# A change to a kernel

A Trainium2 kernel in raw Bass. Each change is traced through the code before it is run; then its result is given, and at the end why.

## The inputs

From the reference program:

~~~python
kernel_name = 'mk_conv_preact_d2_conv_nchw32_f63137'
_drawn_inputs = setup_inputs
def setup_inputs(seed: int = 0):
    np.random.seed(seed)
    _w = jnp.asarray
    def _rec_inputs():
        import jax
        import jax.numpy as jnp
        _gk = jax.random.key(seed)
        x = 7.22e-05 + 1 * jax.random.normal(jax.random.fold_in(_gk, 1), (4, 32, 256, 256), jnp.float32)
        return x
    x = _rec_inputs()
    def _L0_conv_setup():
        import jax, jax.numpy as jnp
        import numpy as np
        PI = np.pi
        EPS_A = 0.0001
        def _frft_1d(x, a):
            a = jnp.clip(a, EPS_A, 2.0 - EPS_A)
            N = x.shape[-1]
            x = jnp.fft.ifftshift(x, axes=-1)
            alpha = a * PI / 2.0
            tan_a2 = jnp.tan(a * PI / 4.0)
            sin_a = jnp.sin(alpha)
            n = jnp.arange(N, dtype=jnp.float32) - N // 2
            c1 = jnp.exp(-1j * PI * n ** 2 * tan_a2 / N)
            c2 = jnp.exp(-1j * PI * n ** 2 / (N * sin_a))
            y = jnp.fft.ifft(jnp.fft.fft(x * c1, axis=-1) * c2, axis=-1)
            y = y * c1 / jnp.sqrt(jnp.abs(sin_a) + 1e-12)
            return jnp.fft.fftshift(y, axes=-1)
        def _frft2d(x, ax, ay):
            y = _frft_1d(x, ay)
            y = jnp.swapaxes(_frft_1d(jnp.swapaxes(y, -1, -2), ax), -1, -2)
            return y
        key = jax.random.key(seed)
        kx, = jax.random.split(key, 1)
        B, C, H, W = (4, 32, 256, 256)
        x = jax.random.normal(kx, (B, C, H, W), dtype=jnp.float32)
        alpha = jnp.float32(0.5)
        w = jnp.zeros((C, 2 * C), dtype=jnp.float32)
        w = w.at[jnp.arange(C), jnp.arange(C)].set(1.0)
        return {'x': x, 'alpha': alpha, 'w': w}
    _L0_conv_all = _L0_conv_setup()
    _L0_conv_in = {k: v for k, v in _L0_conv_all.items() if k in ('alpha', 'w', )}
    del _L0_conv_all
    def _L1_conv_setup():
        import jax, jax.numpy as jnp
        import numpy as np
        key = jax.random.key(seed)
        k1, k2 = jax.random.split(key)
        x = jax.random.normal(k1, (8, 32, 252, 252), dtype=jnp.float32)
        weight = jax.random.normal(k2, (32, 32, 5, 5), dtype=jnp.float32)
        return {'x': x, 'weight': weight}
    _L1_conv_all = _L1_conv_setup()
    _L1_conv_in = {k: v for k, v in _L1_conv_all.items() if k in ('weight', )}
    del _L1_conv_all
    return {
        "x": x,
        "L0_conv_alpha": _L0_conv_in["alpha"],
        "L0_conv_w": _L0_conv_in["w"],
        "L1_conv_weight": _L1_conv_in["weight"],
    }
def setup_inputs(seed=0):
    import zlib
    import numpy as np
    out = dict(_drawn_inputs(seed))
    spreads = {}
    factors = {}
    for name, (base, spread) in spreads.items():
        noise = np.random.default_rng([zlib.crc32(name.encode()), seed]).standard_normal(out[name].shape)
        drawn = base * np.exp(spread * noise) if base else spread * noise
        out[name] = jnp.asarray(drawn.astype(out[name].dtype))
    for name, factor in factors.items():
        out[name] = (out[name] * factor).astype(out[name].dtype)
    return out
~~~

## The kernel

This version passes the check below. Parts that the changes do not touch are left out, as marked.

~~~python
from contextlib import ExitStack
import numpy as np
import concourse.bass as bass
from concourse import mybir
P = 128
F32 = mybir.dt.float32
F16 = mybir.dt.float16
I32 = mybir.dt.int32
ALU = mybir.AluOpType
ACT = mybir.ActivationFunctionType
AX_X = mybir.AxisListType.X
PI = float(np.float32(np.pi))
PI_LOW = float(np.pi - np.float64(np.float32(np.pi)))
HALF_PI = float(np.float32(np.pi / 2))
HALF_PI_LOW = float(np.pi / 2 - np.float64(np.float32(np.pi / 2)))
TWO_PI_A = 6.28125
TWO_PI_B = float(np.float32(2 * np.pi - TWO_PI_A))
TWO_PI_C = float(np.float32(2 * np.pi - TWO_PI_A - np.float64(np.float32(2 * np.pi - TWO_PI_A))))
ROUND = 12582912.0
X_SCALE = 64.0
G_SCALE = 4096.0
W_SCALE = 128.0
EPS = 1e-5
def frft_conv_kernel(nc, x, alpha, grid_sq, dft_cos, dft_sin, mix_w, conv_w, tap, quad_mean, out, x1_dram):
    B, C, H, W = x.shape
    Q = P // C
    NPAIR = C // 2
    NB = H // P
    EW, OW = W // 2 + 1, W // 2 - 1
    NBLK = H // Q + 1
    NUNIT = NBLK // 2 + 1
    HALF = NUNIT // 2
    ROWS = (HALF * 2 * Q, HALF * 2 * Q + Q)
    RMAX = ROWS[1]
    EXT = H + 4
    WP = W + 4
    KT = 5
    NOUT = H // Q // 2
    AHEAD = 3
    LINKS1 = 10
    LINKS2 = 15
    CB = 5
    assert P == Q * C and NB == 2 and NBLK == 65 and NUNIT == 33 and NOUT == 2 * HALF
    with ExitStack() as ctx:
        def sb(name, shape, dt=F32):
            return ctx.enter_context(nc.sbuf_tensor(name, shape, dt))
        psum = ctx.enter_context(nc.psum_tensor("psum", [P, 8, 512], F32))
        arena = sb("arena", [P, 8 * RMAX * C // 2])
        Zflat = arena[:, :].bitcast(F16).rearrange("p (l n) -> p l n", l=8)
        Z = arena[:, :].bitcast(F16).rearrange("p (t k r c) -> p t k r c", t=2, k=4, c=C)
# ... lines 51 to 73 left out
        sq = sb("sq", [P, 2, 2, 2, W])
# ... lines 75 to 91 left out
        names = """primed consts_in first_in0 first_in1 parts_done gcol_hi gcol_lo gcol_ready setup_p setup_v setup_a setup_mm g_ready mid_in link raw_in0 raw_in1 norm_own norm_done raw_n raw_hi raw_lo
            s1_mm s1_free z_hi zmid_in s2_mm y_free odd_done sq_done sum_done r_done d_done rec_done u_done at_done
            sgn_done ang_done mix_mm x1_done st2_done res_in0 res_in1 res_in2 res_in3 x1_out0 x1_out1 x1_out2 x1_out3
            st_in0 st_in1 st1_done st1_v st1_p st1_a gn2_v gn2_p gn2_a w_in w_ready link1 link2
            xc_in xc_more_in xc_pad xc_n xc_extra xc_dif xc_hi xc_lo cv_mm cv_part cv_free cv_out0 cv_out1""".split()
        S = {n: ctx.enter_context(nc.semaphore(n)) for n in names}
# ... lines 98 to 108 left out
        def rows_of(s, n):
            return psum[:, 2 * s:2 * s + 2, :].rearrange("p j (i r) -> p (j i) r", i=2)[:, :, 0:n]
        PRIME = {"raw_n": 2, "raw_lo": 2, "s1_free": 4, "y_free": 2, "cv_free": 2, "cv_part": 2, "cv_out0": 64, "cv_out1": 64,
                 "st1_done": 2, "xc_lo": 1, "w_ready": 1, "x1_out0": 16, "x1_out1": 16, "x1_out2": 16, "x1_out3": 16}
        def wait(eng, name, n):
            eng.wait_ge(S[name], n + PRIME.get(name, 0))
        class Pair:
            def __init__(self, p, j, c, k):
                self.p, self.j, self.c, self.k = p, j, c, k
        def walk(eng, step, n, start, ahead):
            for u, pair in ((0, Pair(0, 0, 0, 0)), (1, None), (2, Pair(1, 1, 0, 0))):
                start(u)
                step(u, u, pair)
            with eng.Fori(0, 3) as i:
                for q in range(4):
                    step(4 * i + (q + 3), (q + 3) % 4,
                         Pair(4 * i + (q + 2), q % 2, 2 * i + (1 + q // 2), (1 + q // 2) % 2))
            for u in range(15, n + 3):
                ahead(u - 15)
                step(u, u % 4, {HALF - 1: Pair(HALF - 2, 0, HALF // 2 - 1, 1), HALF + 1: Pair(HALF - 1, 1, HALF // 2 - 1, 1)}.get(u))
        class Half:
            def __init__(self, b, h, conv, stats):
                self.b, self.h, self.conv, self.stats = b, h, conv, stats
                self.n = HALF + h
                self.first = b * NUNIT + HALF * h
                self.pairs = (b * 2 + h) * NPAIR
                self.chans = (b * 2 + h) * C
                self.rows = ROWS[h]
            def has(self, v):
                return not isinstance(v, int) or 0 <= v < self.n
            def blocks(self, v):
                return 1 if isinstance(v, int) and v == HALF else 2
            def next_chunk(self, pair, j):
                if pair is None or not self.conv or pair.j != j or (self.h and isinstance(pair.c, int) and pair.c == HALF // 2 - 1):
                    return None
                return pair.c + (HALF // 2 * self.h + 1)
            def ended(self, u, pair):
                if not self.conv:
                    return None
                if pair is not None and pair.j == 0 and not (isinstance(u, int) and u == 0):
                    return pair.c + (HALF // 2 * self.h - 1)
                return HALF // 2 * self.h + HALF // 2 - 1 if isinstance(u, int) and u == HALF + 2 else None
            def stat(self, u):
                p = u - 3
                if not self.stats or self.h or (isinstance(p, int) and not 0 <= p < HALF):
                    return None
                return p
        def batches(eng, half, last_conv):
            def batch(b, conv, stats):
                half(Half(b, 0, conv, stats))
                half(Half(b, 1, conv, stats))
            batch(0, False, True)
            with eng.Fori(1, B - 1) as b:
                batch(b, True, True)
            batch(B - 1, True, False)
            last_conv()
        def after(hf):
            if hf.h == 0:
                return Half(hf.b, 1, hf.conv, hf.stats)
            return Half(hf.b + 1, 0, True, True) if hf.stats else None
        GCOL = ((0, 0, EW), (3 * EW, 1, OW))
        def gcol_part(j):
            base, first, n = GCOL[j]
            part = parts[:, j, :].rearrange("p (i n) -> p i n", i=2)[:, :, first:first + n]
            return (part, *(Gcol[:, t, base + n:base + 3 * n].rearrange("p (i n) -> p i n", i=2) for t in range(2)))
        def minus_im(j):
            base, _, n = GCOL[j]
            return [Gcol[:, t, base:base + n] for t in range(2)]
        def four_channels(k):
            return trf[:, 2 * k:2 * k + 2].rearrange("p s b i w -> p (s b) (i w)")
        block = ctx.enter_context(nc.Block())
        @block.sync
        def _(sp):
# ... lines 182 to 189 left out
            def load_stats(b, p):
                wait(sp, "st1_done", b * C + 2 * p)
                for k in range(2):
                    sp.dma_start(stat_in[:, k, :], x_stat[bass.ds(b, 1), :, bass.ds(2 * p + k, 1), :]
                                 .rearrange("b p c n -> (b p) (c n)")).then_inc(st_in[k], 16)
            def load_raw(hf, g, k, free=False):
                if not free:
                    wait(sp, "raw_n", hf.pairs + g - 1)
                sp.dma_start(raw[:, k, :, :, :], x_rows[bass.ds(hf.b, 1), :, bass.ds(2 * g, 2), :, :]
                             .rearrange("b p c k w -> (b p) c k w")).then_inc(raw_in[k], 16)
# ... lines 200 to 206 left out
            for r, (t, im) in enumerate(((0, 0), (0, 0), (1, 0), (0, 1), (0, 1), (1, 1))):
                first = neg_mid[0:1, t, :] if im else Grow[0:1, t, 1, 0, 1:1 + EW]
                second = Grow[0:1, t, 1, 0 if im else 1, 1:1 + EW]
                sp.dma_start(Gmid[r:r + 1, 0:EW], first).then_inc(S["mid_in"], 16)
                sp.dma_start(Gmid[r:r + 1, EW:2 * EW], second).then_inc(S["mid_in"], 16)
            def load_res(hf, u, s):
                b, h = hf.b, hf.h
                per = 9 if s == 0 else 8
                wait(sp, f"x1_out{s}", b * (16 * per) + 64 * h + 4 * (u - s))
                for q in range(Q):
# ... lines 217 to 219 left out
                    elif isinstance(u, int) and u == HALF:
                        r = [H - 1, H - 2, H - 3, 2][q]
                        rows = x[bass.ds(b, 1), :, r:r + 1, :]
                    else:
                        rows = x[bass.ds(b, 1), :, bass.ds(row, 2, step=4), :]
                    sp.dma_start(res[C * q:C * q + C, s, 0:hf.blocks(u), :], rows.rearrange("b c r w -> (b c) r w"))\
                      .then_inc(res_in[s], 16)
            def load_chunk(cb, e, buf=x1t, ring=1):
                wait(sp, "xc_lo", cb * HALF + e + (1 - ring))
                sp.dma_start(buf[:, 0:CB, 1:1 + W], x1_dram[bass.ds(cb, 1), :, bass.ds(4 * e, CB), :]
                             .rearrange("b p j w -> (b p) j w")).then_inc(S["xc_in" if buf is x1t else "xc_more_in"], 16)
            def store_out(cb, c, k):
                wait(sp, "cv_free", cb * NOUT + 2 * c + (k + 1))
                for q in range(Q):
                    sp.dma_start(out[bass.ds(cb, 1), :, bass.ds(16 * c + (4 * k + q), 2, step=8), :]
                                 .rearrange("b c r w -> (b c) r w"), outs[C * q:C * q + C, k, :, :])\
                      .then_inc(cv_out[k], 16)
            def load_weights(cb):
                sp.wait_ge(S["u_done"], (cb + 1) * NUNIT)
                sp.dma_start(convw_raw[:, 0:2], conv_w).then_inc(S["w_in"], 16)
            def start_conv(cb):
                for s in range(4):
                    wait(sp, f"x1_out{s}", (cb + 1) * (16 * (9 if s == 0 else 8)))
                load_chunk(cb, 0)
            def pre(hf):
                load_raw(hf, 1, 1)
                load_raw(hf, 0, 0, free=True)
            def ahead(hf, k):
                if hf and k in (1, 2):
                    load_raw(hf, k + 1, k - 1)
            def half(hf):
# ... lines 251 to 263 left out
                def step(u, s, pair):
                    e = hf.next_chunk(pair, 0)
                    if e is not None:
                        load_chunk(b - 1, e)
                    if hf.stat(u) is not None:
                        load_stats(b + 1, u - 3)
                    if hf.has(u - 1) and not (isinstance(u, int) and u == 1):
                        load_res(hf, u - 1, (s + 3) % 4)
                    if hf.has(u - 3):
                        v, t, m = u - 3, (s + 1) % 4, hf.blocks(u - 3)
                        sp.wait_ge(S["x1_done"], hf.first + v + 1)
                        sp.dma_start(x1_dram[bass.ds(b, 1), :, bass.ds(2 * v + 2 * HALF * hf.h, m), :]
                                     .rearrange("b p j w -> (b p) j w"), res[:, t, 0:m, :]).then_inc(x1_out[t], 16)
                    c = hf.ended(u, pair)
                    if c is not None:
                        for k in range(2):
                            store_out(b - 1, c, k)
# ... lines 281 to 302 left out
        def _(pool):
# ... lines 304 to 309 left out
            for j in range(2):
                part, hi, lo = gcol_part(j)
                ins = nc.gpsimd.tensor_tensor(lo, part, hi, ALU.subtract)
            ins.then_inc(S["gcol_lo"], 1)
            def pair_lo(hf, g, k):
                pool.wait_ge(S["raw_hi"], hf.pairs + g + 1)
                nc.gpsimd.tensor_tensor(split[:, k, 1], fold[:, k % 2], split[:, k, 0], ALU.subtract)\
                    .then_inc(S["raw_lo"], 1)
            def ahead(hf, k):
                if hf and k < 2:
                    pair_lo(hf, k, k)
            def chunk_differences(cb, e, buf=x1t):
                pool.wait_ge(S["xc_n"], cb * HALF + e + 1)
                nc.gpsimd.tensor_tensor(buf[:, 5, :], buf[:, 2, :], buf[:, 3, :], ALU.subtract)\
                    .then_inc(S["xc_extra"], 1)
                nc.gpsimd.tensor_tensor(buf[:, 0, :], buf[:, 0, :], buf[:, 1, :], ALU.subtract)
                pool.wait_ge(S["xc_extra"], cb * HALF + e + 1)
                nc.gpsimd.tensor_tensor(buf[:, 2:5:2, :], buf[:, 2:5:2, :], buf[:, 1:4:2, :], ALU.subtract)\
                    .then_inc(S["xc_dif"], 1)
            def chunk_lo(cb, e, k, buf=x1t):
                pool.wait_ge(S["xc_hi"], cb * HALF + e + 1)
                nc.gpsimd.tensor_tensor(conv_in[:, k, 1], buf[:, :, :], conv_in[:, k, 0], ALU.subtract)\
                    .then_inc(S["xc_lo"], 1)
            def half(hf):
# ... lines 334 to 341 left out
                def step(u, s, pair):
                    if hf.has(u):
                        n = hf.blocks(u)
                        pool.wait_ge(S["sq_done"], hf.first + u + 1)
                        nc.gpsimd.tensor_tensor(sq[:, s % 2, 0, 0:n], sq[:, s % 2, 0, 0:n], sq[:, s % 2, 1, 0:n], ALU.add)\
                            .then_inc(S["sum_done"], 1)
                    if hf.has(u - 1):
                        v, t, m = u - 1, (s + 3) % 4, hf.blocks(u - 1)
                        pool.wait_ge(S["rec_done"], hf.first + v + 1)
                        nc.gpsimd.tensor_tensor(ang[:, t, 0:m], trf[:, t, 0:m, 0, :], sq[:, t % 2, 0, 0:m], ALU.mult)\
                            .then_inc(S["u_done"], 1)
                    if hf.has(u):
                        pool.wait_ge(S["r_done"], hf.first + u + 1)
                        nc.gpsimd.tensor_tensor(sq[:, s % 2, 0, 0:n], sq[:, s % 2, 1, 0:n], mag[:, s, 0:n], ALU.add)\
                            .then_inc(S["d_done"], 1)
                    e = hf.next_chunk(pair, 0)
                    if e is not None:
                        chunk_differences(hf.b - 1, e)
                    e = hf.next_chunk(pair, 1)
                    if e is not None:
                        chunk_lo(hf.b - 1, e, 1 - pair.k)
                walk(pool, step, hf.n, lambda k: None, lambda k: ahead(after(hf), k))
            def last():
                chunk_differences(B - 1, 0)
                chunk_lo(B - 1, 0, 0)
                chunk_differences(B - 1, 1, x1t_more)
                with pool.Fori(0, HALF // 2 - 1) as i:
                    chunk_lo(B - 1, 2 * i + 1, 1, x1t_more)
                    chunk_differences(B - 1, 2 * i + 2, x1t)
                    chunk_lo(B - 1, 2 * i + 2, 0, x1t)
                    chunk_differences(B - 1, 2 * i + 3, x1t_more)
                chunk_lo(B - 1, HALF - 1, 1, x1t_more)
# ... lines 374 to 377 left out
        def _(act):
            A = nc.scalar
            act.wait_ge(S["setup_v"], 1)
            A.activation(grid[:, 0, :], grid[:, 1, :], ACT.Sin).then_inc(S["setup_a"], 1)
            act.wait_ge(S["setup_v"], 2)
            A.activation(grid[:, 1, :], grid[:, 1, :], ACT.Sin).then_inc(S["setup_a"], 1)
            act.wait_ge(S["parts_done"], 1)
            for j in range(2):
                part, hi, lo = gcol_part(j)
                ins = A.copy(hi, part)
            ins.then_inc(S["gcol_hi"], 1)
            act.wait_ge(S["gcol_lo"], 1)
            for j in range(2):
                _, hi, lo = gcol_part(j)
# ... lines 392 to 394 left out
            def root_of_variance1(b):
                act.wait_ge(S["st1_v"], b * 3 + 3)
                A.activation(gn1[:, 3, :], gn1[:, 1, :], ACT.Sqrt).then_inc(S["st1_a"], 1)
            def root_of_variance2(cb):
                act.wait_ge(S["gn2_v"], cb * 4 + 3)
                A.activation(gn2[:, 5:6], gn2[:, 4:5], ACT.Sqrt).then_inc(S["gn2_a"], 1)
            def pair_hi(hf, g, k):
                wait(act, "raw_n", hf.pairs + g + 1)
                A.copy(split[:, k, 0], fold[:, k % 2]).then_inc(S["raw_hi"], 1)
            def normalise(hf, g, k):
                act.wait_ge(S["link1"], (hf.b + 1) * LINKS1)
                act.wait_ge(raw_in[k], (hf.pairs + g) * 8 + (16 - 8 * k))
                A.activation(raw[:, k, 1], raw[:, k, 1], ACT.Identity, bias=gn1[:, 5, bass.ds(g, 1)],
                             scale=gn1[:, 4, bass.ds(g, 1)]).then_inc(S["norm_done"], 1)
            def chunk_hi(cb, e, k, buf=x1t):
                act.wait_ge(S["xc_dif"], cb * HALF + e + 1)
                A.copy(conv_in[:, k, 0], buf[:, :, :]).then_inc(S["xc_hi"], 1)
            def rows_out(cb, c, k):
                act.wait_ge(S["cv_mm"], cb * (3 * HALF) + 3 * c + (2 * k + 1))
                wait(act, f"cv_out{k}", cb * (HALF * 64) + c * 64)
                A.activation(outs[:, k, :, :], psum[:, 5 + 2 * k, :].rearrange("p (j w) -> p j w", j=2),
                             ACT.Identity, bias=gn2[:, 8:9], scale=gn2[:, 9:10]).then_inc(S["cv_part"], 1)
            def ahead(hf, k):
                if hf and k == 0:
                    normalise(hf, 0, 0)
                    normalise(hf, 1, 1)
                    pair_hi(hf, 0, 0)
                if hf and k == 1:
                    pair_hi(hf, 1, 1)
                if hf and k == 2:
                    normalise(hf, 2, 0)
            def half(hf):
                def product_hi(c, s):
                    act.wait_ge(S["s1_mm"], hf.chans + c + 1)
                    A.activation(Z[:, 0, :, 0:hf.rows, bass.ds(c, 1)].rearrange("p k r c -> p k (r c)"),
                                 rows_of(s, hf.rows), ACT.Copy, scale=1.0 / G_SCALE).then_inc(S["z_hi"], 1)
                def pair(g, k):
                    for e in range(2):
                        product_hi(2 * g + e, (2 * k + e) % 4)
                    pair_hi(hf, g + AHEAD, (k + AHEAD) % 4)
                    if not isinstance(g, int) or g + AHEAD + 1 < NPAIR:
                        normalise(hf, g + (AHEAD + 1), (k + AHEAD + 1) % 2)
                pair_hi(hf, 2, 2)
                normalise(hf, 3, 1)
                turns = 1 if hf.h == 0 and hf.conv else 0
                for k in range(4 * turns):
                    pair(k, k)
                if turns:
                    root_of_variance2(hf.b - 1)
                with act.Fori(turns, NPAIR // 4 - 1) as i:
                    for k in range(4):
                        pair(4 * i + k, k)
                pair(NPAIR - 4, 0)
                if hf.h == 0 and hf.conv:
                    chunk_hi(hf.b - 1, 0, 0)
                for c in range(C - 2 * AHEAD, C):
                    product_hi(c, c % 4)
                def angle(u, s):
                    if hf.has(u - 2):
                        v, t, m = u - 2, (s + 2) % 4, hf.blocks(u - 2)
                        act.wait_ge(S["u_done"], hf.first + v + 1)
                        A.activation(ang[:, t, 0:m], ang[:, t, 0:m], ACT.Arctan).then_inc(S["at_done"], 1)
                        A.activation(trf[:, t, 0:m, 1, :], trf[:, t, 0:m, 1, :], ACT.Sign).then_inc(S["sgn_done"], 1)
                def roots(u, s):
                    if hf.has(u):
                        n = hf.blocks(u)
                        wait(act, "y_free", hf.first + u + 1)
                        A.activation(sq[:, s % 2, 0, 0:n], trf[:, s, 0:n, 0, :], ACT.Square)
                        A.activation(sq[:, s % 2, 1, 0:n], trf[:, s, 0:n, 1, :], ACT.Square).then_inc(S["sq_done"], 1)
                        act.wait_ge(S["sum_done"], hf.first + u + 1)
                        A.activation(mag[:, s, 0:n], sq[:, s % 2, 0, 0:n], ACT.Sqrt, bias=tiny[:, 0:1])
                        A.activation(sq[:, s % 2, 1, 0:n], trf[:, s, 0:n, 1, :], ACT.Abs).then_inc(S["r_done"], 1)
                def step(u, s, pair):
                    c = hf.ended(u, pair)
                    if c is not None:
                        rows_out(hf.b - 1, c, 1)
                    if hf.has(u):
                        n = hf.blocks(u)
                        act.wait_ge(S["s2_mm"], hf.first + u + 1)
                        k = 2 * (s % 2)
                        A.copy(odd[:, s % 2, 0:n, :], psum[:, k:k + n, 2 * EW:512])
                        A.copy(trf[:, s, 0:n, :, 0:EW:EW - 1], psum[:, k:k + n, 0:2 * EW]
                               .rearrange("p j (i w) -> p j i w", i=2)[:, :, :, 0:EW:EW - 1]).then_inc(S["odd_done"], 1)
                    angle(u, s)
                    e = hf.next_chunk(pair, 1)
                    if e is not None:
                        chunk_hi(hf.b - 1, e, 1 - pair.k)
                    roots(u, s)
                    if pair is not None and hf.conv and pair.j:
                        rows_out(hf.b - 1, pair.c + HALF // 2 * hf.h, 0)
                def start(k):
                    if k == 2 and hf.h == 1 and hf.stats:
                        root_of_variance1(hf.b + 1)
                walk(act, step, hf.n, start, lambda k: ahead(after(hf), k))
            def last():
                root_of_variance2(B - 1)
                chunk_hi(B - 1, 0, 0)
                with act.Fori(0, HALF // 2 - 1) as i:
                    for k in range(2):
                        chunk_hi(B - 1, 2 * i + (k + 1), 1 - k, (x1t_more, x1t)[k])
                        for e in range(2):
                            rows_out(B - 1, 2 * i + k, e)
                chunk_hi(B - 1, HALF - 1, 1, x1t_more)
                for k in range(4):
                    rows_out(B - 1, HALF - 2 + k // 2, k % 2)
            root_of_variance1(0)
            for k in range(4):
                ahead(Half(0, 0, False, True), k)
            batches(act, half, last)
        @block.vector
        def _(dve):
            V = nc.vector
            chain = [0]
            def link(ins):
                chain[0] += 1
                ins.then_inc(S["link"], 1)
                dve.wait_ge(S["link"], chain[0])
            def first_stats(groups):
                for g in groups:
                    dve.wait_ge(first_in[g % 2], 16 * (g // 2) + 16)
                    for c in range(4):
                        V.bn_stats(bst1[:, 4 * g + c, :], four_channels(g % 2)[:, c, :]).then_inc(S["st1_done"], 1)
            V.memset(ones[:, :], 1.0 / P)
            V.memset(tiny[:, :], 2.0 ** -60)
            dve.wait_ge(S["consts_in"], 16 * 7)
            a = sc[:, 1:2]
            link(V.tensor_scalar(a, sc[:, 0:1], float(np.float32(1e-4)), float(np.float32(2.0 - 1e-4)), ALU.max, ALU.min))
            y, z, acc = ang_s[:, 0, :], ang_s[:, 1, :], ang_s[:, 2, :]
            link(V.tensor_scalar(sc[:, 2:3], a, PI, None, ALU.mult))
            link(V.tensor_scalar(y[:, 0:1], sc[:, 2:3], 0.5, None, ALU.mult))
            link(V.tensor_scalar(y[:, 1:2], sc[:, 2:3], 0.25, None, ALU.mult))
            link(V.tensor_scalar(y[:, 2:3], y[:, 1:2], -1.0, HALF_PI, ALU.mult, ALU.add))
            link(V.tensor_scalar(y[:, 2:3], y[:, 2:3], HALF_PI_LOW, None, ALU.add))
            link(V.tensor_scalar(sc[:, 3:4], y[:, 0:1], -1.0, PI, ALU.mult, ALU.add))
            link(V.tensor_scalar(sc[:, 3:4], sc[:, 3:4], PI_LOW, None, ALU.add))
            link(V.tensor_tensor(y[:, 0:1], y[:, 0:1], sc[:, 3:4], ALU.min))
            link(V.tensor_tensor(z, y, y, ALU.mult))
            fact = [-1 / 6, 1 / 120, -1 / 5040, 1 / 362880, -1 / 39916800, 1 / 6227020800, -1 / 1307674368000]
            link(V.tensor_scalar(acc, z, fact[6], fact[5], ALU.mult, ALU.add))
# ... lines 534 to 553 left out
            link(V.tensor_scalar(kk, kk, ROUND, None, ALU.subtract))
            for part in (TWO_PI_A, TWO_PI_B, TWO_PI_C):
                link(V.scalar_tensor_tensor(th, kk, -part, th, ALU.mult, ALU.add))
            V.tensor_scalar(kk, th, 3.1415925, -3.1415925, ALU.min, ALU.max).then_inc(S["setup_v"], 1)
            dve.wait_ge(S["setup_a"], 1)
# ... lines 559 to 614 left out
            def pair_stats(b, p):
                for k in range(2):
                    dve.wait_ge(st_in[k], (b - 1) * (16 * NPAIR) + 16 * p + 16)
                    V.bn_stats(bst1[:, bass.ds(2 * p + k, 1), :].rearrange("p c s -> p (c s)"), stat_in[:, k, :])\
                        .then_inc(S["st1_done"], 1)
            def link1(ins, b, n):
                ins.then_inc(S["link1"], 1)
                dve.wait_ge(S["link1"], b * LINKS1 + n)
            mean, var, w0, w1 = (gn1[:, n, :] for n in range(4))
            def spread1(b):
                dve.wait_ge(S["st1_done"], (b + 1) * C + PRIME["st1_done"])
                V.memset(gn1[:, 2:4, :], 0.0)
                for g in range(NPAIR):
                    ins = V.bn_aggr(mv1[:, g, :], bst1[:, 2 * g:2 * g + 2, :].rearrange("p c s -> p (c s)"))
                ins.then_inc(S["st1_v"], 1)
            def mean1(b):
                dve.wait_ge(S["st1_p"], b * 2 + 1)
                link1(V.tensor_copy(gn1[:, 0:2, :], sums1.rearrange("p (g s) -> p s g", s=2)), b, 1)
                link1(V.tensor_tensor(w0, mv1[:, :, 0], mean, ALU.subtract), b, 2)
                V.tensor_tensor(w0, w0, w0, ALU.mult).then_inc(S["st1_v"], 1)
# ... lines 635 to 652 left out
            def link2(ins, b, n):
                ins.then_inc(S["link2"], 1)
                dve.wait_ge(S["link2"], b * LINKS2 + n)
            def fold_pair(hf, g, k):
# ... lines 657 to 661 left out
                for c in range(2):
                    dve.wait_ge(S["norm_done" if c else "norm_own"], hf.pairs + g + 1)
                    a = raw[:, k, c]
                    V.tensor_tensor(fold[:, k, 0, c, :, 1:P], a[:, :, 1:P], a[:, :, W - 1:P:-1], ALU.add)
# ... lines 666 to 669 left out
            def ahead(hf, k):
                if hf and k in (0, 1, 3):
                    fold_pair(hf, k - k // 3, (0, 1, None, 0)[k])
            def normalise_x1(cb, e, buf=x1t, loads=None):
                dve.wait_ge(S["xc_in" if buf is x1t else "xc_more_in"], (cb * HALF + e + 1 if loads is None else loads) * 16)
                V.tensor_scalar(buf[:, 0:CB, 1:1 + W], buf[:, 0:CB, 1:1 + W], gn2[:, 11:12], gn2[:, 12:13],
                                ALU.mult, ALU.add).then_inc(S["xc_pad"], 1)
                dve.wait_ge(S["xc_pad"], cb * HALF + e + 1)
                V.tensor_copy(buf[:, 0:CB, 0:1], buf[:, 0:CB, 2:3])
                V.tensor_copy(buf[:, 0:CB, W + 1:W + 2], buf[:, 0:CB, W - 1:W])
                V.tensor_copy(buf[:, 0:CB, W + 2:W + 3], buf[:, 0:CB, W - 2:W - 1])
                V.tensor_copy(buf[:, 0:CB, W + 3:W + 4], buf[:, 0:CB, 3:4]).then_inc(S["xc_n"], 1)
            def add_middle(cb, c):
                dve.wait_ge(S["cv_mm"], cb * (3 * HALF) + 3 * c + 2)
                for k in range(2):
                    wait(dve, "cv_part", cb * NOUT + 2 * c + (k + 1))
                    V.scalar_tensor_tensor(outs[:, k], psum[:, 6, :].rearrange("p (j w) -> p j w", j=2), gn2[:, 9:10],
                                           outs[:, k], ALU.mult, ALU.add).then_inc(S["cv_free"], 1)
            def spread2(b):
                dve.wait_ge(S["st2_done"], (b + 1) * NBLK)
                link2(V.tensor_copy(bst2[0:C, 0, :], bst2[0:C, NBLK - 1, :]), b, 1)
                V.memset(gn2[:, 4:8], 0.0)
                V.bn_aggr(gn2[:, 0:2], bst2[:, 0:NBLK - 1, :].rearrange("p j s -> p (j s)")).then_inc(S["gn2_v"], 1)
            def mean2(b):
                dve.wait_ge(S["gn2_p"], b * 3 + 1)
                link2(V.tensor_copy(gn2[:, 2:4], sums2[:, 0:2]), b, 2)
                link2(V.tensor_tensor(gn2[:, 6:7], gn2[:, 0:1], gn2[:, 2:3], ALU.subtract), b, 3)
                V.tensor_tensor(gn2[:, 7:8], gn2[:, 6:7], gn2[:, 6:7], ALU.mult).then_inc(S["gn2_v"], 1)
            def var2(b):
                dve.wait_ge(S["gn2_p"], b * 3 + 2)
                dve.wait_ge(S["gn2_v"], b * 4 + 2)
                V.scalar_tensor_tensor(gn2[:, 4:5], sums2[:, 2:3], EPS, gn2[:, 3:4], ALU.add, ALU.add)\
                    .then_inc(S["gn2_v"], 1)
# ... lines 703 to 716 left out
            def factor2(b):
                dve.wait_ge(S["gn2_p"], b * 3 + 3)
                link2(V.tensor_scalar(gn2[:, 13:14].bitcast(I32), sums2[:, 3:4].bitcast(I32), 0x7F800000, None,
                                      ALU.bitwise_and), b, 12)
                V.tensor_copy(gn2[:, 8:9], gn2[:, 2:3])
                V.tensor_scalar(gn2[:, 9:10], gn2[:, 13:14], 1.0 / (W_SCALE * X_SCALE), None, ALU.mult)
                link2(V.reciprocal(gn2[:, 14:15], gn2[:, 13:14]), b, 13)
                link2(V.tensor_tensor(convw_raw[:, 2], convw_raw[:, 0], convw_raw[:, 1], ALU.add), b, 14)
                V.tensor_scalar(gn2[:, 14:15], gn2[:, 14:15], W_SCALE, None, ALU.mult).then_inc(S["link2"], 1)
            def weights(b):
                dve.wait_ge(S["link2"], (b + 1) * LINKS2)
                V.tensor_scalar(convw[:, 0], convw_raw[:, :, :, :], gn2[:, 14:15], None, ALU.mult)\
                    .then_inc(S["w_ready"], 1)
                wait(dve, "w_ready", b * 2 + 1)
                V.scalar_tensor_tensor(convw[:, 1], convw_raw[:, :, :, :], gn2[:, 14:15], convw[:, 0],
                                       ALU.mult, ALU.subtract).then_inc(S["w_ready"], 1)
            def half(hf):
                b = hf.b
                def product_lo(c, s):
                    dve.wait_ge(S["z_hi"], hf.chans + c + 1)
                    V.scalar_tensor_tensor(Z[:, 1, :, 0:hf.rows, bass.ds(c, 1)].rearrange("p k r c -> p k (r c)"),
                                           rows_of(s, hf.rows), 1.0 / G_SCALE,
                                           Z[:, 0, :, 0:hf.rows, bass.ds(c, 1)].rearrange("p k r c -> p k (r c)"),
                                           ALU.mult, ALU.subtract).then_inc(S["s1_free"], 1)
                def pair(g, k):
                    fold_pair(hf, g + AHEAD, (k + AHEAD) % 2)
                    for e in range(2):
                        product_lo(2 * g + e, (2 * k + e) % 4)
                parts = {1: mean2, 3: var2, 4: scale2, 5: factor2} if hf.h == 0 and hf.conv else {}
                if parts:
                    spread2(b - 1)
                peeled = 7 if parts else 1
                for g in range(peeled):
                    pair(g, g)
                    if g in parts:
                        parts[g](b - 1)
                with dve.Fori(0, (NPAIR - AHEAD - peeled) // 2) as i:
                    for k in range(2):
                        pair(2 * i + (k + peeled), k + peeled)
                if parts:
                    normalise_x1(b - 1, 0)
                    weights(b - 1)
                for c in range(C - 2 * AHEAD, C):
                    product_lo(c, c % 4)
                def step(u, s, pair):
                    c = hf.ended(u, pair)
                    if c is not None:
                        add_middle(b - 1, c)
                    if hf.has(u):
                        n, k = hf.blocks(u), 2 * (s % 2)
                        dve.wait_ge(S["odd_done"], hf.first + u + 1)
                        ev = psum[:, k:k + n, 0:2 * EW].rearrange("p j (i w) -> p j i w", i=2)[:, :, :, 1:EW - 1]
                        od = odd[:, s % 2, 0:n, :].rearrange("p j (i w) -> p j i w", i=2)
                        V.tensor_tensor(trf[:, s, 0:n, :, 1:EW - 1], ev, od, ALU.add)
                        V.tensor_tensor(trf[:, s, 0:n, :, W - 1:EW - 1:-1], ev, od, ALU.subtract).then_inc(S["y_free"], 1)
                    if hf.has(u - 1):
                        v, t, m = u - 1, (s + 3) % 4, hf.blocks(u - 1)
                        d = sq[:, t % 2, 0, 0:m]
                        dve.wait_ge(S["d_done"], hf.first + v + 1)
                        V.reciprocal(d, d).then_inc(S["rec_done"], 1)
                    if hf.has(u - 2):
                        v, t, m = u - 2, (s + 2) % 4, hf.blocks(u - 2)
                        dve.wait_ge(S["sgn_done"], hf.first + v + 1)
                        V.scalar_tensor_tensor(ang[:, t, 0:m], ang[:, t, 0:m], float(np.pi / 4), trf[:, t, 0:m, 1, :],
                                               ALU.subtract, ALU.mult).then_inc(S["ang_done"], 1)
                    if hf.has(u - 3):
                        v, t, m = u - 3, (s + 1) % 4, hf.blocks(u - 3)
                        per = 9 if t == 0 else 8
                        dve.wait_ge(S["mix_mm"], hf.first + v + 1)
                        if isinstance(v, int):
                            dve.wait_ge(res_in[t], b * (64 * per) + 256 * hf.h + 64 * (v // 4 + 1))
                        else:
                            dve.wait_ge(res_in[t], b * (64 * per) + 256 * hf.h + 16 * v + (64 - 16 * t))
                        V.tensor_tensor(res[:, t, 0:m, :], psum[:, 4, 0:256 * m].rearrange("p (j w) -> p j w", j=m),
                                        res[:, t, 0:m, :], ALU.add).then_inc(S["x1_done"], 1)
                        dve.wait_ge(S["x1_done"], hf.first + v + 1)
                        for e in range(m):
                            V.bn_stats(bst2[:, bass.ds(2 * v + (e + 2 * HALF * hf.h), 1), :].rearrange("p c s -> p (c s)"),
                                       res[:, t, e, :]).then_inc(S["st2_done"], 1)
                    if hf.stat(u) is not None:
                        pair_stats(b + 1, u - 3)
                    e = hf.next_chunk(pair, 0)
                    if e is not None:
                        normalise_x1(b - 1, e)
                def start(k):
                    if hf.h == 1 and hf.stats:
                        (spread1, mean1, scale1)[k](b + 1)
                walk(dve, step, hf.n, start, lambda k: ahead(after(hf), k))
            def last():
                for part in (spread2, mean2, var2, scale2, factor2):
                    part(B - 1)
                normalise_x1(B - 1, 0)
                weights(B - 1)
                normalise_x1(B - 1, 1, x1t_more, 1)
                with dve.Fori(0, HALF // 2 - 1) as i:
                    for e, buf, loads in ((0, x1t, (B - 1) * HALF + i + 2), (1, x1t_more, i + 2)):
                        normalise_x1(B - 1, 2 * i + (e + 2), buf, loads)
                        add_middle(B - 1, 2 * i + e)
                for c in (HALF - 2, HALF - 1):
                    add_middle(B - 1, c)
            for k in range(4):
                ahead(Half(0, 0, False, True), k)
            batches(dve, half, last)
        @block.tensor
        def _(pe):
            T = nc.tensor
            pe.wait_ge(S["g_ready"], 1)
            for j, r, tables in ((0, 0, (0,)), (1, 0, (1,)), (2, 1, (0, 1))):
                terms = [(t, k) for t in tables for k in range(2)]
                for t, k in terms:
                    ins = T.matmul(psum[:, j, :], dft[:, t, k, P * r:P * r + P], kern[:, t, k, :],
                                   start=(t, k) == terms[0], stop=(t, k) == terms[-1])
            ins.then_inc(S["setup_mm"], 1)
            def sum1(b, n):
                pe.wait_ge(S["st1_v"], b * 3 + (n + 1))
                if n == 0:
                    T.matmul(sums1, ones[:, :], mv1[:, :, :].rearrange("p g s -> p (g s)"), start=True, stop=True)\
                        .then_inc(S["st1_p"], 1)
                else:
                    T.matmul(sums1_sq, ones[:, :], gn1[:, 2, :], start=True, stop=True).then_inc(S["st1_p"], 1)
            def sum2(cb, n):
                pe.wait_ge(S["gn2_v"], cb * 4 + (1, 2, 4)[n])
                to, by, of = ((sums2[:, 0:2], quadm, gn2[:, 0:2]), (sums2[:, 2:3], quadm, gn2[:, 7:8]),
                              (sums2[:, 3:4], ones, wmax[:, 1:2]))[n]
                T.matmul(to, by[:, :], of, start=True, stop=True).then_inc(S["gn2_p"], 1)
            def sum2_read(cb, n):
                name, value = (("link2", cb * LINKS2 + 2), ("gn2_v", cb * 4 + 3), ("link2", cb * LINKS2 + 12))[n]
                pe.wait_ge(S[name], value)
            def conv_part(cb, chunk, k, j):
# ... lines 846 to 848 left out
                cut = len(passes) // 2
                for n, mine in ((0, passes), (1, passes[:cut])) if j == 0 else ((1, passes[cut:]), (2, passes)):
                    if n == 0:
                        wait(pe, "cv_part", cb * NOUT + 2 * chunk - 1)
                    if n == 1 and j == 0:
                        wait(pe, "cv_free", cb * NOUT + 2 * chunk)
                    if n == 2:
                        wait(pe, "cv_part", cb * NOUT + 2 * chunk)
                    blocks = (slice(0, 6, 5), slice(1, 4, 2), slice(2, 5, 2))[n]
                    for kx, xt, wt in mine:
                        ins = T.matmul(psum[:, 5 + n, :], convw[:, wt, (0, 2, 1)[n], kx, :],
                                       conv_in[:, k, xt, blocks, 4 - kx:4 - kx + W],
                                       start=(kx, xt, wt) == passes[0], stop=(kx, xt, wt) == passes[-1])
                    if n != 1 or j == 1:
                        ins.then_inc(S["cv_mm"], 1)
            def half(hf):
                b, R = hf.b, hf.rows
                first_row = ROWS[0] * hf.h
                def channel(c, k, e, sums=None):
                    s = (2 * k + e) % 4
                    wait(pe, "s1_free", hf.chans + c - 3)
                    first = not isinstance(hf.first, int) or hf.first > 0
                    if first and s == 0:
                        wait(pe, "y_free", hf.first)
                    if first and s == 2:
                        pe.wait_ge(S["x1_done"], hf.first)
                    if s >= 2 and hf.conv:
                        wait(pe, "cv_free", (b - 1) * NOUT + HALF * hf.h)
                    if sums is not None:
                        sum2(b - 1, sums)
                    for f in range(2):
                        n = 0
                        if f == 1 and sums is not None:
                            sum2_read(b - 1, sums)
                        for kb in range(NB):
                            for xt, gt in ((0, 0), (0, 1), (1, 0)):
                                ins = T.matmul(psum[:, 2 * s + f, :].rearrange("p (i r) -> p i r", i=2)[:, :, 0:R],
                                               split[:, k, xt, f, e, kb, :],
                                               Grow[:, gt, kb, :, first_row:first_row + R], start=n == 0, stop=n == 5)
                                n += 1
                    ins.then_inc(S["s1_mm"], 1)
                pe.wait_ge(S["g_ready"], 2)
                def rows_pair(g, k, sums=None):
                    wait(pe, "raw_lo", hf.pairs + g + 1)
                    for e in range(2):
                        channel(2 * g + e, k, e, None if e else sums)
                turns = 2 if hf.h == 0 and hf.conv else 0
                for g in range(4 * turns):
                    rows_pair(g, g % 4, {3: 0, 5: 1, 7: 2}.get(g))
                with pe.Fori(turns, NPAIR // 4) as i:
                    for k in range(4):
                        rows_pair(4 * i + k, k)
                def transform(u, s, n):
                    if isinstance(u, int) and u == 0:
                        pe.wait_ge(S["gcol_ready"], 1)
                        pe.wait_ge(S["mid_in"], 192)
                        pe.wait_ge(S["zmid_in"], (b * 2 + hf.h + 1) * 96)
                    wait(pe, "y_free", hf.first + u - 1)
                    for j in range(n):
                        cols = bass.ds((2 * u + j) * P, P)
                        for f, base, w, at in ((0, 0, EW, 0), (1, 3 * EW, OW, 2 * EW)):
                            dst = psum[:, 2 * (s % 2) + j, at:at + 2 * w]
                            m = 0
                            for ri in range(2):
                                for zt, gt in ((0, 0), (0, 1), (1, 0)):
                                    c0 = base + (1 - ri) * w
                                    ins = T.matmul(dst, Zflat[:, 4 * zt + 2 * f + ri, cols], Gcol[:, gt, c0:c0 + 2 * w],
                                                   start=m == 0, stop=f == 1 and m == 5)
                                    m += 1
                            if f == 0:
                                ins = T.matmul(dst, Zmid[:, cols], Gmid[:, :], start=False, stop=True)
                    ins.then_inc(S["s2_mm"], 1)
                def mix(u, s, n):
                    pe.wait_ge(S["ang_done"], hf.first + u + 1)
                    if not isinstance(hf.first + u, int) or hf.first + u > 0:
                        pe.wait_ge(S["x1_done"], hf.first + u)
                    dst = psum[:, 4, 0:256 * n]
                    T.matmul(dst, mixw[:, 0, :], mag[:, s, 0:n].rearrange("p j w -> p (j w)"), start=True, stop=False)
                    T.matmul(dst, mixw[:, 1, :], ang[:, s, 0:n].rearrange("p j w -> p (j w)"),
                             start=False, stop=True).then_inc(S["mix_mm"], 1)
                def step(u, s, pair):
                    if isinstance(u, int) and u == 0:
                        wait(pe, "s1_free", hf.chans + C)
                    def part():
                        if pair is not None and hf.conv:
                            conv_part(b - 1, pair.c + HALF // 2 * hf.h, pair.k, pair.j)
                    early = isinstance(u, int) and u in (0, HALF + 1)
                    if early:
                        part()
                    if hf.has(u):
                        transform(u, s, hf.blocks(u))
                    if hf.has(u - 3):
                        mix(u - 3, (s + 1) % 4, hf.blocks(u - 3))
                    if not early:
                        part()
                def start(k):
                    if k and hf.h == 1 and hf.stats:
                        sum1(b + 1, k - 1)
                walk(pe, step, hf.n, start, lambda k: None)
            def last():
                wait(pe, "cv_free", (B - 1) * NOUT)
                for n in range(3):
                    sum2(B - 1, n)
                with pe.Fori(0, HALF // 2) as i:
                    for k in range(2):
                        for j in range(2):
                            conv_part(B - 1, 2 * i + k, k, j)
            for n in range(2):
                sum1(0, n)
            batches(pe, half, last)
def kernel(**inputs):
    import concourse.bacc as bacc
    from concourse.bass_utils import run_bass_kernel_spmd
    f32 = mybir.dt.float32
    x = np.ascontiguousarray(inputs["x"])
    B, C, H, W = x.shape
    Q = P // C
    w0 = np.asarray(inputs["L0_conv_w"])
    w1 = np.asarray(inputs["L1_conv_weight"])
    KT = w1.shape[-1]
    mix_w = np.zeros((P, 2, P), w0.dtype)
    for q in range(Q):
        for part in range(2):
            mix_w[q * C:(q + 1) * C, part, q * C:(q + 1) * C] = w0[:, part * C:(part + 1) * C].T
    conv_w = np.zeros((P, 2, KT, P), w1.dtype)
    tap = np.zeros((P, 2, P), np.float32)
    for q in range(Q):
        for ky in range(KT):
            kb, qi = divmod(q + 4 - ky, Q)
            for kx in range(KT):
                conv_w[qi * C:(qi + 1) * C, kb, kx, q * C:(q + 1) * C] = w1[:, :, ky, kx].T
        kb, qi = divmod(q + 1, Q)
        tap[qi * C:(qi + 1) * C, kb, q * C:(q + 1) * C] = np.eye(C, dtype=np.float32)
    group = (np.arange(P) % C) // 2
    quad_mean = ((group[:, None] == group[None, :]) / (2.0 * Q)).astype(np.float32)
    n = np.arange(W)
    pos = np.minimum(n, W - n).astype(np.float64) ** 2
    frq = (n - W // 2).astype(np.float64) ** 2
    grid_sq = np.concatenate([pos.reshape(2, P).T, frq.reshape(2, P).T, np.tile(pos, (P, 1))], axis=1).astype(np.float32)
    turn = 2 * np.pi * (np.outer(n, n) % W) / W
    arrays = {
        "x": x, "alpha": np.asarray(inputs["L0_conv_alpha"]).reshape(1, 1), "grid_sq": grid_sq,
        "dft_cos": np.cos(turn).astype(np.float32), "dft_sin": np.sin(turn).astype(np.float32),
        "mix_w": mix_w, "conv_w": conv_w, "tap": tap, "quad_mean": quad_mean,
    }
    nc = bacc.Bacc("TRN2", target_bir_lowering=False, num_devices=1)
    args = [nc.dram_tensor(k, a.shape, f32, kind="ExternalInput").ap() for k, a in arrays.items()]
    args.append(nc.dram_tensor("out", x.shape, f32, kind="ExternalOutput").ap())
    args.append(nc.dram_tensor("x1_dram", (B, P, H // Q + 1, W), f32, kind="Internal").ap())
    frft_conv_kernel(nc, *args)
# ... lines 999 to 1001 left out
~~~

## The check

Each version is built for the chip and then run in the instruction-level simulator with its race detector on. The run must end, and the outputs must be finite and agree with the reference within bounds. A version can fail by a data race, a semaphore race, a deadlock, NaN or inf, wrong values, a read of memory that it has not written, or a refusal by the build. The simulator fills memory that was never written with NaN and refuses most reads of bytes that still belong to an earlier tile. The race detector takes semaphore waits and drains, with what follows from them, as order. Queue order serves between TensorE's matmuls and transposes, except in the row-tile case below; on another engine it does not order a compute instruction's write after an earlier compute instruction's read, whatever the distance. It also counts as data races, when nothing orders them, two engines on one PSUM bank and 32-partition quadrant, reads included; two matmuls from different row tiles of one tiling mode into one bank and quadrant; and two Pool instructions in which different Q7 cores both read or both write the same 16 partitions, the cores being counted from each operand's start partition. A wait on an engine's compute instruction covers its earlier compute instructions. Most reads of SBUF or PSUM bytes last written under another tensor's name are refused, padding included.

## Change 1, to the kernel above

~~~diff
--- before.py
+++ after.py
@@ -449,9 +449,9 @@
                     chunk_hi(hf.b - 1, 0, 0)
                 for c in range(C - 2 * AHEAD, C):
                     product_hi(c, c % 4)
-                def angle(u, s):
-                    if hf.has(u - 2):
-                        v, t, m = u - 2, (s + 2) % 4, hf.blocks(u - 2)
+                def angle(v, t):
+                    if hf.has(v):
+                        m = hf.blocks(v)
                         act.wait_ge(S["u_done"], hf.first + v + 1)
                         A.activation(ang[:, t, 0:m], ang[:, t, 0:m], ACT.Arctan).then_inc(S["at_done"], 1)
                         A.activation(trf[:, t, 0:m, 1, :], trf[:, t, 0:m, 1, :], ACT.Sign).then_inc(S["sgn_done"], 1)
@@ -475,7 +475,9 @@
                         A.copy(odd[:, s % 2, 0:n, :], psum[:, k:k + n, 2 * EW:512])
                         A.copy(trf[:, s, 0:n, :, 0:EW:EW - 1], psum[:, k:k + n, 0:2 * EW]
                                .rearrange("p j (i w) -> p j i w", i=2)[:, :, :, 0:EW:EW - 1]).then_inc(S["odd_done"], 1)
-                    angle(u, s)
+                    if s % 2:
+                        angle(u - 3, (s + 1) % 4)
+                        angle(u - 2, (s + 2) % 4)
                     e = hf.next_chunk(pair, 1)
                     if e is not None:
                         chunk_hi(hf.b - 1, e, 1 - pair.k)
@@ -774,8 +776,10 @@
                         d = sq[:, t % 2, 0, 0:m]
                         dve.wait_ge(S["d_done"], hf.first + v + 1)
                         V.reciprocal(d, d).then_inc(S["rec_done"], 1)
-                    if hf.has(u - 2):
-                        v, t, m = u - 2, (s + 2) % 4, hf.blocks(u - 2)
+                    for v, t in ((u - 3, (s + 1) % 4), (u - 2, (s + 2) % 4)) if s % 2 else ():
+                        if not hf.has(v):
+                            continue
+                        m = hf.blocks(v)
                         dve.wait_ge(S["sgn_done"], hf.first + v + 1)
                         V.scalar_tensor_tensor(ang[:, t, 0:m], ang[:, t, 0:m], float(np.pi / 4), trf[:, t, 0:m, 1, :],
                                                ALU.subtract, ALU.mult).then_inc(S["ang_done"], 1)
@@ -937,10 +941,10 @@
                         part()
                     if hf.has(u):
                         transform(u, s, hf.blocks(u))
+                    if not early:
+                        part()
                     if hf.has(u - 3):
                         mix(u - 3, (s + 1) % 4, hf.blocks(u - 3))
-                    if not early:
-                        part()
                 def start(k):
                     if k and hf.h == 1 and hf.stats:
                         sum1(b + 1, k - 1)
~~~

### Trace

1. The hunks, in order.
 - ACT `angle(u, s)` becomes `angle(v, t)`: same `u_done` wait, same Arctan on `ang[:, t]`, Sign on `trf[:, t, :, 1]`, increments of `at_done` and `sgn_done`.
 - ACT `step`: `angle(u, s)` on every step becomes, on odd `s` only, angle for `u - 3` and then `u - 2`.
 - DVE `step`: the `ang` multiply by sign (waits `sgn_done`, increments `ang_done`) is paired the same way.
 - PE `step`: non-early `part()` (banks 5 to 7, `cv_*`) moves ahead of `mix(u - 3)` (bank 4, `ang_done`, `x1_done`, `mix_mm`).

2. Coverage of v. HALF is 16, so `hf.n` is 16 or 17 and `walk` runs u = 0 to 18 or 19. u = 1 gives v = -2, -1, both refused by `has`. u = 3 gives 0, 1; in the Fori, q = 0 has s = 3 and v = 4i, 4i+1; q = 2 has s = 1 and v = 4i+2, 4i+3. u = 17 gives 14, 15. For n = 17, u = 19 gives 16 and the refused 17. Slots: `(s + 1) % 4` is (u-3) mod 4 and `(s + 2) % 4` is (u-2) mod 4. Every v occurs once, in ascending order, so the counts of `sgn_done` and `ang_done` still match `hf.first + v + 1`.

3. Could PE hang in `mix`? At u = 3 PE needs `ang_done` for v = 0, which DVE gives in step 3 before its own `mix_mm` wait. DVE needs `sgn_done` from ACT step 3, which needs `s2_mm` for u = 3 (transform precedes mix) and `u_done` for v = 1, from Pool step 2. At u = 19, v = 16 follows the same chain. At even u, v = u - 3 was finished in step u - 1. No cycle.

4. Could the moved `part()` hang? At u = 3, chunk 1, j = 0: bank 5 needs `cv_part` of `rows_out(0, 0)`, issued at the end of ACT step 2. Bank 6 needs `cv_free` of `add_middle(0)`, at the start of DVE step 3, whose `cv_mm` comes from PE step 2 and whose second `cv_part` comes from the start of ACT step 3. None of them needs `mix(0)` of step 3. The chunk's own hi and lo pieces belong to ACT and Pool step 2. At j = 1, bank 7 waits `cv_part` at 2·chunk, given a step earlier. Lines of `conv_part` are left out; a printed bank wait stands before each bank's first write of a chunk. Closed.

5. Does the later angle collide with the four slots of `trf` and `ang`? For v = 0 DVE reads `trf[:, 0]` in step 3; ACT rewrites its edge columns in step 4 after `s2_mm` for u = 4. PE issued that transform after `mix(0)`, which waited `ang_done` for v = 0. Pool rewrites `ang[:, 0]` in step 5, behind `rec_done`, whose DVE instruction follows an `odd_done` that also descends from PE after `mix(0)`. Closed by `pe.wait_ge(S["ang_done"], hf.first + u + 1)`.

6. What left ACT's even steps? The removed block contained `act.wait_ge(S["u_done"], hf.first + v + 1)` for v = u - 2, standing ahead of `roots(u, s)`. Did `roots` lean on it? `roots` writes `sq[:, s % 2, 0, 0:n]` by Square. `sq` has two slots, so u and u - 2 share one. Pool's `u_done` instruction reads `sq[:, t % 2, 0, 0:m]` for v = u - 2, in Pool step u - 1. Before the change the wait on `u_done` put that Pool read before the Square. On odd u it still does.

7. Take even u = 2 of batch 0, h = 0. Pool step 1 is, in order: `sum_done` for u = 1; the multiply reading `sq[:, 0, 0]` for v = 0 (`u_done`); `d_done` for u = 1. ACT step 2 writes `sq[:, 0, 0]`. The ACT waits before that write are:
 - `sum_done` for u = 1, in ACT step 1: it covers Pool only up to the sum, which stands before the multiply.
 - `s2_mm` for u = 2: PE's wait there is `y_free` of an earlier transform, with no Pool instruction past the multiply.
 - `y_free` for u = 2: DVE has by then waited `d_done` for v = 0 (Pool step 0) and issued the reciprocal of v = 0. Its wait on `d_done` for v = 1 comes after the `y_free` increment of step 2.

 So `rec_done` for v = 0 releases the Pool read, and the same DVE stream then releases the ACT Square; nothing joins the two.

8. Does another wait supply it? `chunk_hi` on steps with j = 1 waits `xc_dif`, and Pool's `chunk_differences` comes after the multiply in an odd step, so middle conv steps such as u = 4 may be covered. Batch 0 is `batch(0, False, True)`: `next_chunk` returns None and `chunk_hi` is not issued. `rows_out` needs conv as well. `ahead` begins only at u = 15. `start` does something only for h = 1. SP feeds neither ACT wait. u = 2 has no cover, and u = 4 through 14 of batch 0 repeat the pattern: at u = 4, DVE step 3 waits `sgn_done` for v = 1, hence `u_done` for v = 1, while the multiply in question is v = 2.

9. Nature of the conflict: a Pool read and an ACT write of the same SBUF bytes, on engines that the Trainium skill's architecture page describes as parallel instruction streams synchronized only through semaphores. If the Square lands first, the angle for v = 0 also uses a wrong divisor; the missing order stands regardless of timing. The DVE reciprocal's write of the same slot is ordered, since `y_free` for u = 2 follows it on DVE.

10. Weighing. The pairing counts, the slots of `ang` and `trf`, and the PE reordering all hold, with no deadlock found. The certain fault is the lost `u_done` wait before the Square on even steps, first met at u = 2 of the first half: an unordered Pool read against an ACT write of `sq[:, 0, 0]`. Wrong values would be possible only through the same race. The forecast is a data race.

Verdict before the run: it fails with a data race (chance of passing: 4 in 100).

### Result

The version failed with a data race.

~~~text
RaceCondition: Single-core race (core 0)
WRITE(sq) without proper synchronization with prior op READ(sq) which is Pool instruction #29, but this WRITE is only synchronized with Pool instructions through #28.
Prior Instruction I-3807 :  PL TensorTensor wait:S[rec_done]>=1 out=[dt.float32@ang_set:[[2048, 128], [1, 512]]] in=[dt.float32@trf_set:[[4096, 128], [512, 2], [1, 256]], dt.float32@sq_set:[[2048, 128], [1, 512]]] op=AluOpType.mult  update:S[u_done]++1
Current Instruction I-4982 : ACT Activation wait:S[y_free]>=5 out=[dt.float32@sq_set:[[2048, 128], [1, 512]]] in=[dt.float32@trf_set+2048:[[4096, 128], [512, 2], [1, 256]], 0, 1, 0] func=ActivationFunctionType.Square 
~~~

## Trying a fix

Step 7 found this fault. Pool's multiply waiting rec_done>=1 is the READ (#29, u_done++1); ACT's Square for u = 2, waiting y_free>=5 (PRIME 2 included), is the WRITE, ordered only through #28. Even-step `roots` needs Pool's `u_done` for u - 2.

~~~diff
--- before.py
+++ after.py
@@ -459,4 +459,6 @@
                     if hf.has(u):
                         n = hf.blocks(u)
+                        if s % 2 == 0 and hf.has(u - 2):
+                            act.wait_ge(S["u_done"], hf.first + u - 1)
                         wait(act, "y_free", hf.first + u + 1)
                         A.activation(sq[:, s % 2, 0, 0:n], trf[:, s, 0:n, 0, :], ACT.Square)
~~~

For v = u - 2 the count `hf.first + v + 1` equals `hf.first + u - 1`, so each even Square follows Pool's read of its slot. Odd steps keep that order through `angle`; u = 0 follows the previous half's last angle. The added wait needs only DVE and Pool work of step u - 1, so no cycle appears. Pairing stays intact. The remaining risk is a hidden dependence on the removed even-step waits in left-out lines. Chance of passing: 91 in 100.

The patched version passed the check.

The run confirms that the new wait suffices in the simulator, paired angles and moved `part()` included; the patched version was not run on a chip. The patch cures the fault and gives up only letting even Squares start before Pool's multiply. No other printed place needs mending. Two forecast details are wrong: u = 0 of `batch(0, False, True)`, h = 0, has no previous half, and `rec_done` also rests, through `odd_done`, on ACT and PE.

## Why change 1 failed

The deciding rule is the check's: semaphore waits, with what follows from them, give order between engines. Before the change, `angle(u, s)` supplied it on every step with a block u - 2, because its `u_done` wait stood ahead of `roots(u, s)`. The Trainium skill's architecture page likewise calls unsynchronized concurrent access a real hazard, so a chip could overwrite the reciprocal before Pool reads it; this was not run on a chip.

The trace in hindsight. The forecast was right. Steps 6 and 7 decided it: step 6 asked what else leaned on the removed wait, and step 7 took u = 2 and showed that the remaining waits stop short of the multiply. Step 8's repeats at even u from 4 through 14 in batch 0 follow from the code, but no message names them. Step 4 rested partly on `conv_part`, whose first lines are left out; the patched version keeps the paired angles and the moved `part()`, so its clean run settles the doubts of steps 3 to 5 for the simulator only.

To carry over. When a block with a semaphore wait is moved or made conditional on one engine, list the later reads and writes that the wait also ordered, on that engine and on engines that wait on it, such as the writes to a two-slot buffer whose slots are each rewritten every second step, and look for another wait covering each step where it no longer runs.
